# A change to a kernel

A Trainium2 kernel in raw Bass. Each change is traced through the code before it is run; then its result is given, and at the end why.

## The inputs

From the reference program:

~~~python
kernel_name = 'mk_adj_resnorm_d2_adj_r2_a623fd'
_drawn_inputs = setup_inputs
def setup_inputs(seed: int=0):
    np.random.seed(seed)
    _w = jnp.asarray
    def _rec_inputs():
        import jax
        import jax.numpy as jnp
        _gk = jax.random.key(seed)
        x = -0.000929 + 1 * jax.random.normal(jax.random.fold_in(_gk, 1), (8192, 64), jnp.float32)
        _a = jax.random.bernoulli(jax.random.fold_in(_gk, 2), 0.000488281, (8192, 8192))
        _a = jnp.logical_or(_a, jnp.swapaxes(_a, -1, -2))
        _a = jnp.logical_or(_a, jnp.eye(8192, dtype=bool))
        _af = _a.astype(jnp.float32)
        adj = _af
        return (x, adj)
    x, adj = _rec_inputs()
    def _L0_gnn_setup():
        import jax, jax.numpy as jnp
        import numpy as np
        N, D_IN, D_OUT = (8192, 64, 64)
        AVG_DEG = 32.0
        L2_EPS = 1e-12
        key = jax.random.key(seed)
        kx, ka, kw, kb = jax.random.split(key, 4)
        X = jax.random.normal(kx, (N, D_IN), dtype=jnp.float32)
        adj = (jax.random.uniform(ka, (N, N)) < AVG_DEG / N).astype(jnp.float32)
        bound = 1.0 / np.sqrt(2 * D_IN)
        W = jax.random.uniform(kw, (2 * D_IN, D_OUT), dtype=jnp.float32, minval=-bound, maxval=bound)
        b = jax.random.uniform(kb, (D_OUT,), dtype=jnp.float32, minval=-bound, maxval=bound)
        return {'X': X, 'adj': adj, 'W': W, 'b': b}
    _L0_gnn_all = _L0_gnn_setup()
    _L0_gnn_in = {k: v for k, v in _L0_gnn_all.items() if k in ('W', 'b')}
    del _L0_gnn_all
    def _L1_gnn_setup():
        import jax, jax.numpy as jnp
        import numpy as np
        N = 8192
        F = 64
        O = 64
        key = jax.random.key(seed)
        k1, k2, k3 = jax.random.split(key, 3)
        features = jax.random.normal(k1, (N, F), dtype=jnp.float32)
        adj = jax.random.uniform(k2, (N, N), dtype=jnp.float32)
        W = jax.random.normal(k3, (O, 2 * F), dtype=jnp.float32)
        return {'features': features, 'adj': adj, 'W': W}
    _L1_gnn_all = _L1_gnn_setup()
    _L1_gnn_in = {k: v for k, v in _L1_gnn_all.items() if k in ('W',)}
    del _L1_gnn_all
    return {'x': x, 'adj': adj, 'L0_gnn_W': _L0_gnn_in['W'], 'L0_gnn_b': _L0_gnn_in['b'], 'L1_gnn_W': _L1_gnn_in['W']}
def setup_inputs(seed=0):
    import zlib
    import numpy as np
    out = dict(_drawn_inputs(seed))
    spreads = {}
    factors = {'L0_gnn_b': 2.874}
    for name, (base, spread) in spreads.items():
        noise = np.random.default_rng([zlib.crc32(name.encode()), seed]).standard_normal(out[name].shape)
        drawn = base * np.exp(spread * noise) if base else spread * noise
        out[name] = jnp.asarray(drawn.astype(out[name].dtype))
    for name, factor in factors.items():
        out[name] = (out[name] * factor).astype(out[name].dtype)
    return out
~~~

## The kernel

This version passes the check below. Parts that the changes do not touch are left out, as marked.

~~~python
from contextlib import ExitStack
import concourse.bass as bass
from concourse import mybir
F32 = mybir.dt.float32
F16 = mybir.dt.float16
BF16 = mybir.dt.bfloat16
FP8 = mybir.dt.float8e4
U8 = mybir.dt.uint8
U16 = mybir.dt.uint16
U32 = mybir.dt.uint32
I32 = mybir.dt.int32
ALU = mybir.AluOpType
ACT = mybir.ActivationFunctionType
AX_X = mybir.AxisListType.X
N = 8192
F = 64
P = 128
NB = N // P
CH = 2048
NC = N // CH
CB = CH // P
R = 6
BR = 4
NE = NB // BR
START = [0, 12, 20, 28, 36, 44, 52]
LAG = 4
NQ = len(START)
W = 8
HP = 2 * F
XW = HP + 1
GW = HP + XW
PK = P // 8
PKW = PK // 4
TG = 8
NV = NB // TG
VR = 6
BIT4 = 0x40404040
EPS = 1e-5
YS = 2.0 ** 11
GS = 2.0 ** 7
CS = 2 * YS
YSQ_MAX, YSQ_MIN = 1000.0 * YS * YS, 2.0 ** -14 * YS * YS
W_MAX = 7.9
ROUND = 8388608.0
def low(q):
    return max(0, START[q] - LAG)
def seg(slot):
    return max(q for q in range(NQ) if START[q] <= slot)
def row_seg(n):
    return seg(min(n + 1, NB - 1))
TAIL = low(NQ - 1)
WIDTH = [W] * (NQ - 1) + [NB - TAIL]
ROWS = [START[s + 1] - 1 for s in range(NQ - 1)] + [NB]
BASE = [sum(ROWS[t] * WIDTH[t] * PKW for t in range(s)) for s in range(NQ + 1)]
def piece(slot):
    q = seg(slot)
    end = START[q + 1] if q + 1 < NQ else NB
    j, steps = slot - START[q], end - START[q]
    return j * ROWS[q - 1] // steps, (j + 1) * ROWS[q - 1] // steps
PIECE = max(piece(n)[1] - piece(n)[0] for n in range(START[1], NB))
def turn(slot):
    return slot - START[1]
class Links:
    def __init__(self, eng, sem):
        self.eng, self.sem, self.n = eng, sem, 0
    def __call__(self, ins):
        self.n += 1
        ins.then_inc(self.sem, 1)
        self.eng.wait_ge(self.sem, self.n)
class LoopLinks:
    def __init__(self, eng, sem, settle, base):
        self.eng, self.sem, self.settle, self.base, self.n = eng, sem, settle, base, 0
    def __call__(self, ins):
        self.n += 1
        ins.then_inc(self.sem, 1)
        value = self.base + self.n
        if not isinstance(value, int):
            self.eng.compute_val(value)
            self.settle(self.eng)
        self.eng.wait_ge(self.sem, value)
    def at(self, base):
        self.base, self.n = base, 0
def gnn_kernel(nc, x, adj, w0, b0, w1, out):
    ctx = ExitStack()
    with ctx:
        def sb(name, shape, dt):
            return ctx.enter_context(nc.sbuf_tensor(name, shape, dt))
        def ps(name, shape, dt):
            return ctx.enter_context(nc.psum_tensor(name, shape, dt))
        def sem(name):
            return ctx.enter_context(nc.semaphore(name))
        a_in = sb("a_in", [P, R, CH], F32)
        e8 = sb("e8", [P, NC, CH], FP8)
        pk = sb("pk", [P, 2, NB * PK], U8)
        t_sb = sb("t_sb", [P, NB, P], FP8)
        store = sb("store", [P, BASE[NQ]], U32)
        u_sb = sb("u_sb", [P, PIECE * W, P], FP8)
        yg = sb("yg", [P, NB, GW + 1], F16)
        x_sb = sb("x_sb", [P, NB, F], F32)
        acc = sb("acc", [P, NB, F], F32)
        agg = sb("agg", [P, 2, BR, GW], F32)
        half_sum = sb("half_sum", [P, NB, NC], F32)
        junk = sb("junk", [P, 2, CH], U8)
        dcol = sb("dcol", [P, NB], F32)
        ysq = sb("ysq", [P, NB], F32)
        z_sb = sb("z_sb", [P, BR, F], F32)
        r_sb = sb("r_sb", [P, BR, F], F32)
        y_sb = sb("y_sb", [P, BR, F], F32)
        q_sb = sb("q_sb", [P, BR, F], F32)
        h_sb = sb("h_sb", [P, BR, F], F32)
        h_t = sb("h_t", [F, BR, P], F32)
        s_sb = sb("s_sb", [P, BR, F], F32)
        small = sb("small", [P, 8, BR], F32)
        fvar = sb("fvar", [P, 2, NB], F32)
        bad = sb("bad", [P, 4], F32)
        bad_i = sb("bad_i", [1, 1], I32)
        ident = sb("ident", [P, P], F32)
        id8 = sb("id8", [P, P], FP8)
        pow_f = sb("pow_f", [P, PK], F32)
        pow_bf = sb("pow_bf", [P, PK], BF16)
        ones_f = sb("ones_f", [P, P], F32)
        minus_half = sb("minus_half", [P, TG], F32)
        w0_sb = sb("w0_sb", [P, F], F32)
        w1_raw = sb("w1_raw", [F, P], F32)
        w1_sb = sb("w1_sb", [P, F], F32)
        w2_sb = sb("w2_sb", [F, 2 * F], F32)
        b0_sb = sb("b0_sb", [1, F], F32)
        wy_sb = sb("wy_sb", [F + 1, 2 * F], F32)
        g_hi, g_lo = (yg[:, :, i * F:(i + 1) * F] for i in range(2))
        y_hi, y_lo = (yg[:, :, HP + i * F:HP + (i + 1) * F] for i in range(2))
        scratch = store[:, BASE[NQ] - CB * F:BASE[NQ]].bitcast(F32).rearrange("p (b f) -> p b f", f=F)
        v_sb = a_in[:, :, :].rearrange("p c i -> p (c i)").bitcast(FP8).rearrange(
            "p (s b i) -> p s b i", s=VR, i=P)
        o_sb = e8[:, :, :].rearrange("p c i -> p (c i)").bitcast(F32).rearrange("p (s k f) -> p s k f", s=4, f=F)
        sqf = t_sb[:, :, :].rearrange("p b i -> p (b i)").bitcast(F32).rearrange("p (s k f) -> p s k f", s=4, f=F)
        p_ps = ps("p_ps", [P, 2, 512], F32)
        s_ps = ps("s_ps", [P, 2, 512], F32)
        u_ps = ps("u_ps", [P, 2, 512], F32)
        c_ps = ps("c_ps", [P, BR, P], F32)
        z_ps = ps("z_ps", [P, BR, P], F32)
        v_ps = [t[:, :, :].rearrange("p a b -> p (a b)").rearrange("p (k f) -> p k f", f=HP)
                for t in (u_ps, p_ps, s_ps)]
        u_rows = v_ps[0]
        z_flat = z_ps[:, :, :].rearrange("p k i -> p (k i)")
        u_banks = u_ps[:, :, :].rearrange("p a (k i) -> p a k i", i=P)
        xt_ps = [c_ps[:, :, :], u_banks[:, 0, :, :]]
        y_ps = [z_ps[:, :, :], u_banks[:, 1, :, :]]
        s_in = [sem(f"s_in{i}") for i in range(R)]
        s_x = [sem(f"s_x{q}") for q in range(NC)]
        s_w = sem("s_w")
        s_const = sem("s_const")
        s_pow = sem("s_pow")
        s_w1t = sem("s_w1t")
        s_w1 = sem("s_w1")
        s_w2 = sem("s_w2")
        s_wy = sem("s_wy")
        s_xtps = sem("s_xtps")
        s_xt = sem("s_xt")
        s_yps = sem("s_yps")
        s_yhi = sem("s_yhi")
        s_ylo = sem("s_ylo")
        s_e = sem("s_e")
        s_half = sem("s_half")
        s_pps = sem("s_pps")
        s_pk = sem("s_pk")
        s_store = sem("s_store")
        s_t = sem("s_t")
        s_sum = sem("s_sum")
        s_agg = sem("s_agg")
        s_u = sem("s_u")
        s_ups = sem("s_ups")
        s_uadd = sem("s_uadd")
        s_var = sem("s_var")
        s_root = sem("s_root")
        s_hn = sem("s_hn")
        s_htps = sem("s_htps")
        s_ht = sem("s_ht")
        s_gps = sem("s_gps")
        s_ghi = sem("s_ghi")
        s_glo = sem("s_glo")
        s_acc = sem("s_acc")
        s_v = sem("s_v")
        s_vps = sem("s_vps")
        s_vadd = sem("s_vadd")
        s_sq = sem("s_sq")
        s_fvar = sem("s_fvar")
        s_froot = sem("s_froot")
        s_o = sem("s_o")
        s_out = [sem(f"s_out{i}") for i in range(4)]
        s_bad = sem("s_bad")
        s_badps = sem("s_badps")
        s_flag = sem("s_flag")
        s_dve = sem("s_dve")
        s_pool = sem("s_pool")
        out_g = out.rearrange("(g k p) f -> g p k f", k=TG, p=P)
        out_v = out.rearrange("(e k p) f -> e p k f", k=BR, p=P)
        adj_v = adj.rearrange("(n p) c -> n p c", p=P)
        x_v = x.rearrange("(n p) f -> p n f", p=P)
        def words(ap):
            return ap.rearrange("p b i -> p (b i)").bitcast(U32).rearrange("p (b w) -> p b w", w=P // 4)
        pk_w = pk[:, :, :].rearrange("p s i -> p (s i)").bitcast(U32).rearrange("p (s w) -> p s w", s=2)
        def stored(s, row, rows):
            w = WIDTH[s] * PKW
            return store[:, BASE[s] + row * w:BASE[s] + (row + rows) * w]
        def lows(n):
            return low(row_seg(n))
        agg_flat = agg[:, :, :, :].rearrange("p a k f -> p (a k f)")
        hs_flat = half_sum[:, :, :].rearrange("p n c -> p (n c)")
        x_t = agg_flat[0:F + 1, 0:2 * BR * P].rearrange("p (s k i) -> p s k i", s=2, i=P)
        cat, cat_t = (agg_flat[:, i * BR * P:(i + 1) * BR * P].rearrange("p (k f) -> p k f", f=P) for i in range(2))
        nsum = s_sb
        degp1, rdeg2 = (hs_flat[:, i * NB:(i + 1) * NB] for i in range(2))
        g_small = agg_flat[:, 2 * BR * P:2 * BR * P + 8 * BR].rearrange("p (s k) -> p s k", k=BR)
        g_feat = store[:, 0:NB * (F + 1)].bitcast(F32).rearrange("p (n f) -> p n f", f=F + 1)
        g_agg = store[:, NB * (F + 1):2 * NB * (F + 1)].bitcast(F32).rearrange("p (n f) -> p n f", f=F + 1)
        g_t = store[:, 2 * NB * (F + 1):2 * NB * (F + 1) + 2 * BR * P].bitcast(F32).rearrange(
            "p (s b i) -> p s b i", s=2, i=P)
        GQ = NB // BR
        tf_ps = [p_ps[:, i, :].rearrange("p (b i) -> p b i", i=P) for i in range(2)]
        g_x = sem("g_x")
        g_in = [sem(f"g_in{c}") for c in range(NC)]
        g_tps = sem("g_tps")
        g_tsb = sem("g_tsb")
        g_use = sem("g_use")
        g_took = sem("g_took")
        g_ready = sem("g_ready")
# ... lines 227 to 229 left out
        g_zps = sem("g_zps")
        g_z = sem("g_z")
        g_var = sem("g_var")
        g_root = sem("g_root")
        g_o = sem("g_o")
        g_out = sem("g_out")
        def count(eng, value):
            if not isinstance(value, int):
                eng.compute_val(value)
            return value
        def settle(eng):
            eng.wait_ge(s_const, 1)
        def if_bad(eng, general):
            eng.wait_ge(s_flag, 1)
            verdict = eng.value_load(bad_i[0:1, 0:1], min_val=0, max_val=P)
            with eng.If(verdict != 0):
                for i in range(4):
                    eng.wait_ge(s_out[i], 16 * NV // 4)
                general()
        block = ctx.enter_context(nc.Block())
        @block.sync
        def _(sp):
            for n in range(NB):
                for c in range(NC):
                    t = n * NC + c
                    if t >= R:
                        sp.wait_ge(s_e, t - R + 1)
                        sp.wait_ge(s_half, t - R + 1)
                    sp.dma_start(a_in[:, t % R, :], adj_v[n, :, c * CH:(c + 1) * CH]).then_inc(s_in[t % R], 16)
            for g in range(NV):
                sp.wait_ge(s_o, g + 1)
                sp.dma_start(out_g[g, :, :, :], o_sb[:, g % 4, :, :]).then_inc(s_out[g % 4], 16)
            for i in range(4):
                sp.wait_ge(s_out[i], 16 * NV // 4)
            def general_sp():
                sp.sem_inc(g_out, 16)
                for q in range(NC):
                    sp.dma_start(g_feat[:, q * CB:(q + 1) * CB, 0:F], x_v[:, q * CB:(q + 1) * CB, :]).then_inc(g_x, 16)
                for layer in range(2):
                    with sp.Fori(0, NB) as n:
                        for c in range(NC):
                            sp.wait_ge(g_tps, n * GQ + (layer * NB * GQ + 1))
                            sp.dma_start(a_in[:, c, :], adj_v[bass.ds(n, 1), :, c * CH:(c + 1) * CH]
                                         .rearrange("a p c -> (a p) c")).then_inc(g_in[c], 16)
                with sp.Fori(0, NE) as e:
                    sp.wait_ge(g_o, e + 1)
                    sp.dma_start(out_v[bass.ds(e, 1), :, :, :].rearrange("a p k f -> (a p) k f"),
                                 o_sb[:, 0, 0:BR, :]).then_inc(g_out, 16)
                sp.wait_ge(g_out, 16 * NE + 16)
            if_bad(sp, general_sp)
        @block.tensor
        def _(pe):
            def pack_chunk(n, c):
                pe.wait_ge(s_e, n * NC + c + 1)
                if c % 2 == 0 and n:
                    pe.wait_ge(s_pk, (n - 1) * 2 + c // 2 + 1)
                for b in range(CB):
                    at = ((c % 2) * CB + b) * PK
                    last = nc.tensor.matmul(p_ps[:, c // 2, at:at + PK], e8[:, c, b * P:(b + 1) * P],
                                            pow_bf[:, :], start=True, stop=True)
                last.then_inc(s_pps, 1)
            def sum_quarter(n, i):
                if i % 2 == 0:
                    pe.wait_ge(s_t, n * 2 + i // 2 + 1)
                if i == 0 and n >= 2:
                    pe.wait_ge(s_agg, n - 1)
                if n == 0:
                    pe.wait_ge(s_ylo, (i + 1) * NE // NC)
                for b in range(i * CB, (i + 1) * CB):
                    at = 0 if b < lows(n) else HP
                    last = nc.tensor.matmul(s_ps[:, n % 2, at:GW], t_sb[:, b, :], yg[:, b, at:GW],
                                            start=(b == 0), stop=False)
                if i == 3:
                    last = nc.tensor.matmul(s_ps[:, n % 2, HP:GW], id8[:, :], yg[:, n, HP:GW],
                                            start=False, stop=True)
                if i % 2:
                    last.then_inc(s_sum, 1)
            def catch_up(n, part):
                q, (r0, r1) = seg(n), piece(n)
                if part == 0:
                    pe.wait_ge(s_u, turn(n) + 1)
                    if turn(n):
                        pe.wait_ge(s_uadd, turn(n))
                half = (r1 - r0 + 1) // 2
                for r in (range(half), range(half, r1 - r0))[part]:
                    for b in range(W):
                        last = nc.tensor.matmul(u_rows[:, r, :], u_sb[:, r * W + b, :],
                                                yg[:, low(q - 1) + b, 0:HP], start=(b == 0), stop=(b == W - 1))
                    if r == r1 - r0 - 1:
                        last.then_inc(s_ups, 1)
            def transpose_x(g):
                pe.wait_ge(s_x[g * NC // NE], 16)
                if g >= 2:
                    pe.wait_ge(s_xt, g - 1)
                for k in range(BR):
                    last = nc.tensor.transpose(xt_ps[g % 2][0:F, k, :], x_sb[:, g * BR + k, :], ident[:, :])
                last.then_inc(s_xtps, 1)
            def dense_x(g):
                pe.wait_ge(s_xt, g + 1)
                if g >= 2:
                    pe.wait_ge(s_ylo, g - 1)
                for k in range(BR):
                    last = nc.tensor.matmul(y_ps[g % 2][:, k, :], x_t[:, g % 2, k, :], wy_sb[:, :],
                                            start=True, stop=True)
                last.then_inc(s_yps, 1)
            def dense_products(src, w, bias):
                for k in range(BR):
                    last = nc.tensor.matmul(z_flat[:, k * F:(k + 1) * F], src[:, k, :], w[:, :],
                                            start=True, stop=not bias)
                    if bias:
                        last = nc.tensor.matmul(z_flat[:, k * F:(k + 1) * F], ones_f[0:1, :], b0_sb[0:1, :],
                                                start=False, stop=True)
                return last
            def transpose_h(e):
                pe.wait_ge(s_hn, e + 1)
                if e:
                    pe.wait_ge(s_ht, e)
                for k in range(BR):
                    last = nc.tensor.transpose(c_ps[0:F, k, :], h_sb[:, k, :], ident[:, :])
                last.then_inc(s_htps, 1)
            def dense_h(e):
                pe.wait_ge(s_ht, e + 1)
                if e == 0:
                    pe.wait_ge(s_w2, 1)
                else:
                    pe.wait_ge(s_acc, e)
                for k in range(BR):
                    last = nc.tensor.matmul(z_ps[:, k, :], h_t[:, k, :], w2_sb[:, :], start=True, stop=True)
                last.then_inc(s_gps, 1)
            def tail_sums(j):
                pe.wait_ge(s_v, j + 1)
                if j >= 3:
                    pe.wait_ge(s_vadd, j - 2)
                at = TAIL + (j // NV) * W
                for r in range(TG):
                    for b in range(W):
                        last = nc.tensor.matmul(v_ps[j % 3][:, r, :], v_sb[:, j % VR, r * W + b, :],
                                                yg[:, at + b, 0:HP], start=(b == 0), stop=(b == W - 1))
                last.then_inc(s_vps, 1)
            def general_pe():
                for t in (g_tps, g_use, g_catps):
                    pe.sem_inc(t, 1)
                for layer in range(2):
                    w, bias = ((w0_sb, True), (w1_sb, False))[layer]
                    def transpose_group(n, g):
                        if g % (GQ // NC) == 0:
                            pe.wait_ge(g_in[g * NC // GQ], n * 16 + (layer * NB + 1) * 16)
                        if g >= 2:
                            pe.wait_ge(g_tsb, n * GQ + (layer * NB * GQ + g))
                        for b in range(BR):
                            col = (g * BR + b) * P
                            last = nc.tensor.transpose(tf_ps[g % 2][:, b, :],
                                                       a_in[:, col // CH, col % CH:col % CH + P], ident[:, :])
                        last.then_inc(g_tps, 1)
                    pe.wait_ge(g_ready, layer * NE + 1)
                    with pe.Fori(0, NB) as n:
                        pe.wait_ge(g_tsb, n * GQ + (layer * NB * GQ + 1))
                        pe.wait_ge(g_took, n + (layer * NB + 1))
                        transpose_group(n, 0)
                        for g in range(GQ):
                            if g + 1 < GQ:
                                transpose_group(n, g + 1)
                            pe.wait_ge(g_tsb, n * GQ + (layer * NB * GQ + g + 2))
                            for b in range(BR):
                                last = nc.tensor.matmul(s_ps[:, 0, 0:F + 1], g_t[:, g % 2, b, :],
                                                        g_feat[:, g * BR + b, :],
                                                        start=(g == 0 and b == 0), stop=(g == GQ - 1 and b == BR - 1))
                            last.then_inc(g_use, 1)
                    with pe.Fori(0, NE) as e:
                        b = e + layer * NE
                        pe.wait_ge(g_cat, b + 1)
                        for k in range(BR):
                            last = nc.tensor.transpose(c_ps[:, k, :], cat[:, k, :], ident[:, :])
                        last.then_inc(g_catps, 1)
                        pe.wait_ge(g_catt, b + 1)
                        dense_products(cat_t, w, bias).then_inc(g_zps, 1)
            pe.wait_ge(s_const, 1)
            pe.wait_ge(s_pow, 1)
            pe.wait_ge(s_w, 96)
            pe.wait_ge(s_wy, 1)
            nc.tensor.transpose(c_ps[:, 0, 0:F], w1_raw[:, :], ident[0:F, 0:F])
            for i in range(2):
                last = nc.tensor.transpose(c_ps[0:F, 1 + i, 0:F], w1_raw[:, i * F:(i + 1) * F], ident[0:F, 0:F])
            last.then_inc(s_w1t, 1)
            pe.wait_ge(s_w1, 1)
            for n in range(NB):
                e, k = n // BR - 1, n % BR
                if e >= 0 and k == 3:
                    dense_h(e)
                for c in range(NC):
                    pack_chunk(n, c)
                    if n == 1:
                        for g in range(c * NE // NC, (c + 1) * NE // NC):
                            if g == 0:
                                transpose_x(0)
                            if g + 1 < NE:
                                transpose_x(g + 1)
                            dense_x(g)
                    if e >= 0 and (k, c) == (2, 3):
                        transpose_h(e)
                    if n and n == START[seg(n)] and c == (low(seg(n)) - 1) // CB:
                        pe.wait_ge(s_glo, low(seg(n)) // BR)
                    if n:
                        sum_quarter(n - 1, c)
                    if n >= START[1] and c in (1, 2):
                        catch_up(n, c - 1)
            e = NE - 1
            for c in range(NC):
                sum_quarter(NB - 1, c)
            pe.wait_ge(s_agg, NB)
            pe.wait_ge(s_uadd, NB - START[1])
            tail_sums(0)
            tail_sums(1)
            tail_sums(2)
            transpose_h(e)
            tail_sums(3)
            dense_h(e)
            tail_sums(4)
            tail_sums(5)
            tail_sums(6)
            tail_sums(7)
            pe.wait_ge(s_glo, NE)
            for j in range(NV, 2 * NV):
                tail_sums(j)
                if j == NV + 4:
                    pe.wait_ge(s_bad, 1)
                    nc.tensor.matmul(c_ps[0:1, 0, 0:1], bad[:, 0:1], ones_f[:, 0:1], start=True,
                                     stop=True).then_inc(s_badps, 1)
            if_bad(pe, general_pe)
        @block.scalar
        def _(act):
            act.dma_start(w0_sb[:, :], w0[:, :]).then_inc(s_w, 16)
            act.dma_start(w1_raw[:, :], w1[:, :]).then_inc(s_w, 16)
            act.dma_start(b0_sb[0:1, :], b0.unsqueeze(0)).then_inc(s_w, 16)
            for i in range(2):
                act.dma_start(wy_sb[0:F, i * F:(i + 1) * F], w0[i * F:(i + 1) * F, :]).then_inc(s_w, 16)
            act.dma_start(wy_sb[F:F + 1, 0:F], b0.unsqueeze(0)).then_inc(s_w, 16)
            halves = [a_in[:, i, :].bitcast(U16).rearrange("p (b two) -> p b two", two=2)[:, :, 1]
                      for i in range(R)]
            def sum_codes(n, c):
                t = n * NC + c
                act.wait_ge(s_in[t % R], 16 * (t // R + 1))
                if t >= 2:
                    act.wait_ge(s_half, t - 1)
                nc.scalar.activation(junk[:, t % 2, :], halves[t % R], ACT.Copy, scale=1.0 / 128,
                                     accum_out=half_sum[:, n, c:c + 1]).then_inc(s_half, 1)
            def take_packed(n, h):
                act.wait_ge(s_pps, n * NC + 2 * h + 2)
                if n >= 2:
                    act.wait_ge(s_t, (n - 2) * 2 + h + 1)
                    act.wait_ge(s_store, n - 1)
                nc.scalar.copy(pk[:, n % 2, h * 512:(h + 1) * 512], p_ps[:, h, :]).then_inc(s_pk, 1)
            def take_sums(n):
                e, k = n // BR, n % BR
                act.wait_ge(s_sum, n * 2 + 2)
                if k == 0 and e >= 2:
                    act.wait_ge(s_acc, e - 1)
                at = 0 if lows(n) else HP
                nc.scalar.copy(agg[:, e % 2, k, at:GW], s_ps[:, n % 2, at:GW]).then_inc(s_agg, 1)
            def take_h(e):
                act.wait_ge(s_htps, e + 1)
                if e:
                    act.wait_ge(s_gps, e)
                nc.scalar.copy(h_t[:, :, :].rearrange("p k i -> p (k i)"),
                               c_ps[0:F, :, :].rearrange("p k i -> p (k i)")).then_inc(s_ht, 1)
            def take_g(e):
                act.wait_ge(s_gps, e + 1)
                nc.scalar.copy(g_hi[:, e * BR:(e + 1) * BR, :], z_ps[:, :, 0:F]).then_inc(s_ghi, 1)
            def take_xt(g):
                act.wait_ge(s_xtps, g + 1)
                if g >= 2:
                    act.wait_ge(s_yps, g - 1)
                else:
                    act.wait_ge(s_wy, 1)
                nc.scalar.copy(x_t[0:F, g % 2, :, :], xt_ps[g % 2][0:F, :, :]).then_inc(s_xt, 1)
            def take_y(g):
                act.wait_ge(s_yps, g + 1)
                nc.scalar.copy(y_hi[:, g * BR:(g + 1) * BR, :], y_ps[g % 2][:, :, F:2 * F]).then_inc(s_yhi, 1)
            def take_xs(c):
                for g in range(c * NE // NC, (c + 1) * NE // NC):
                    if g == 0:
                        take_xt(0)
                    if g + 1 < NE:
                        take_xt(g + 1)
                    take_y(g)
            def squares(g):
                act.wait_ge(s_vadd, NV + g + 1)
                if g >= 4:
                    act.wait_ge(s_fvar, g - 3)
                nc.scalar.activation(sqf[:, g % 4, :, :], acc[:, g * TG:(g + 1) * TG, :], ACT.Square
                                     ).then_inc(s_sq, 1)
            def finish(g):
                act.wait_ge(s_froot, g + 1)
                if g >= 4:
                    act.wait_ge(s_out[g % 4], 16)
                for k in range(TG):
                    n = g * TG + k
                    last = nc.scalar.activation(o_sb[:, g % 4, k, :], acc[:, n, :], ACT.Copy,
                                                scale=fvar[:, 1, n:n + 1])
                last.then_inc(s_o, 1)
            def general_act():
                act.sem_inc(g_tsb, 1)
                for layer in range(2):
                    with act.Fori(0, NB) as n:
                        for g in range(GQ):
                            act.wait_ge(g_tps, n * GQ + (layer * NB * GQ + g + 2))
                            if g >= 2:
                                act.wait_ge(g_use, n * GQ + (layer * NB * GQ + g))
                            else:
                                act.wait_ge(g_use, n * GQ + (layer * NB * GQ + 1))
                            nc.scalar.copy(g_t[:, g % 2, :, :], tf_ps[g % 2]).then_inc(g_tsb, 1)
                    with act.Fori(0, NE) as e:
                        b = e + layer * NE
                        act.wait_ge(g_catps, b + 2)
                        nc.scalar.copy(cat_t[:, :, :], c_ps[:, :, :]).then_inc(g_catt, 1)
                        act.wait_ge(g_zps, b + 1)
                        nc.scalar.activation(r_sb[:, :, :].rearrange("p k i -> p (k i)"), z_flat[:, 0:BR * F],
                                             ACT.Copy if layer else ACT.Relu).then_inc(g_z, 1)
            act.wait_ge(s_w1t, 1)
            nc.scalar.copy(w1_sb[:, :], c_ps[:, 0, 0:F])
            nc.scalar.copy(w2_sb[:, 0:F], c_ps[0:F, 2, 0:F])
            nc.scalar.copy(w2_sb[:, F:2 * F], c_ps[0:F, 1, 0:F]).then_inc(s_w1, 1)
            for n in range(NB):
                e, k = n // BR - 1, n % BR
                sum_codes(n, 0)
                if n == 1:
                    take_xs(0)
                if e >= 0 and k == 3:
                    take_g(e)
                sum_codes(n, 1)
                if n == 1:
                    take_xs(1)
                if n:
                    take_packed(n - 1, 1)
                if n >= 2:
                    take_sums(n - 2)
                sum_codes(n, 2)
                if n == 1:
                    take_xs(2)
                take_packed(n, 0)
                sum_codes(n, 3)
                if n == 1:
                    take_xs(3)
                if e >= 0 and k == 2:
                    take_h(e)
            e = NE - 1
            take_packed(NB - 1, 1)
            take_sums(NB - 2)
            take_sums(NB - 1)
            take_h(e)
            take_g(e)
            for g in range(NV + 1):
                if g < NV:
                    squares(g)
                if g:
                    finish(g - 1)
            if_bad(act, general_act)
        @block.vector
        def _(dve):
            link = Links(dve, s_dve)
            bc = lambda t, k: t.unsqueeze(2).to_broadcast([P, k, F])
            dve.wait_ge(s_const, 1)
            link(nc.vector.tensor_copy(pow_f[:, :], ident[:, P - PK:P]))
            for g in range(6, -1, -1):
                link(nc.vector.scalar_tensor_tensor(out=pow_f[:, :], in0=pow_f[:, :], scalar=2.0,
                                                    in1=ident[:, g * PK:(g + 1) * PK], op0=ALU.mult, op1=ALU.add))
            nc.vector.tensor_scalar(id8[:, :], ident[:, :], 2.0, None, ALU.mult, saturate=False)
            nc.vector.tensor_copy(pow_bf[:, :], pow_f[:, :]).then_inc(s_pow, 1)
            link(nc.vector.memset(yg[:, :, 2 * HP:GW], YS))
            link(nc.vector.memset(wy_sb[F:F + 1, F:2 * F], 0.0))
            link(nc.vector.memset(x_t[F:F + 1, :, :, :], 1.0))
            dve.wait_ge(s_w, 96)
            nc.vector.tensor_scalar(wy_sb[0:F, F:2 * F], wy_sb[0:F, F:2 * F], YS, None, ALU.mult).then_inc(s_wy, 1)
            def split_y(c):
                for g in range(c * NE // NC, (c + 1) * NE // NC):
                    rows = slice(g * BR, (g + 1) * BR)
                    dve.wait_ge(s_yhi, g + 1)
                    nc.vector.tensor_copy(acc[:, rows, :], y_ps[g % 2][:, :, 0:F])
                    nc.vector.tensor_tensor(y_lo[:, rows, :], y_ps[g % 2][:, :, F:2 * F], y_hi[:, rows, :],
                                            ALU.subtract).then_inc(s_ylo, 1)
            def guard_y(q):
                cols = slice(q * CB, (q + 1) * CB)
                link(nc.vector.tensor_tensor(scratch, y_hi[:, cols, :], y_hi[:, cols, :], ALU.mult))
                link(nc.vector.tensor_reduce(ysq[:, cols], scratch, AX_X, ALU.add))
            def centre_w(w, rows, one):
                if one:
                    link(nc.vector.tensor_tensor(w[0:F, :], w[0:F, :], ident[0:F, 0:F], ALU.add))
                link(nc.vector.tensor_reduce(small[0:rows, 0, 0:1], w, AX_X, ALU.add))
                link(nc.vector.tensor_scalar(small[0:rows, 0, 0:1], small[0:rows, 0, 0:1], 1.0 / F, None, ALU.mult))
                link(nc.vector.tensor_tensor(w, w, small[0:rows, 0, 0:1].to_broadcast([rows, F]), ALU.subtract))
            def weights():
                dve.wait_ge(s_w1, 1)
                centre_w(w1_sb[:, :], P, True)
                centre_w(w2_sb[:, 0:F], F, False)
                centre_w(w2_sb[:, F:2 * F], F, True)
                link(nc.vector.memset(bad[:, 1:2], 0.0))
                link(nc.vector.tensor_tensor(q_sb[0:F, 0, :], w2_sb[:, 0:F], w2_sb[:, 0:F], ALU.mult))
                link(nc.vector.tensor_reduce(bad[0:F, 1:2], q_sb[0:F, 0, :], AX_X, ALU.max))
                link(nc.vector.tensor_scalar(w2_sb[:, 0:F], w2_sb[:, 0:F], GS, None, ALU.mult))
                nc.vector.tensor_scalar(w2_sb[:, F:2 * F], w2_sb[:, F:2 * F], 2 * GS / CS, None,
                                        ALU.mult).then_inc(s_w2, 1)
            def compare(n, c):
                t = n * NC + c
                dve.wait_ge(s_in[t % R], 16 * (t // R + 1))
                if t >= NC:
                    dve.wait_ge(s_pps, t - NC + 1)
                nc.vector.tensor_scalar(e8[:, c, :], a_in[:, t % R, :], 1.0, None, ALU.is_equal,
                                        saturate=False).then_inc(s_e, 1)
            def unpack_planes(plane, src):
                for g in range(8):
                    op, by = (ALU.logical_shift_left, 6 - g) if g < 7 else (ALU.logical_shift_right, 1)
                    ins = nc.vector.tensor_scalar(plane(g), src, by, BIT4, op, ALU.bitwise_and)
                return ins
            def unpack(n, h):
                dve.wait_ge(s_pk, n * 2 + h + 1)
                if n:
                    dve.wait_ge(s_sum, (n - 1) * 2 + h + 1)
                half = slice(h * NB // 2, (h + 1) * NB // 2)
                dst = words(t_sb[:, half, :])
                unpack_planes(lambda g: dst[:, :, g * PKW:(g + 1) * PKW],
                              pk_w[:, n % 2, :].rearrange("p (b w) -> p b w", w=PKW)[:, half, :]).then_inc(s_t, 1)
            def unpack_piece(n):
                q, (r0, r1) = seg(n), piece(n)
                dve.wait_ge(s_store, r1)
                if turn(n):
                    dve.wait_ge(s_ups, turn(n))
                dst = words(u_sb[:, 0:(r1 - r0) * W, :])
                unpack_planes(lambda g: dst[:, :, g * PKW:(g + 1) * PKW],
                              stored(q - 1, r0, r1 - r0).rearrange("p (b w) -> p b w", w=PKW)).then_inc(s_u, 1)
            def add_piece(n):
                r0, r1 = piece(n)
                dve.wait_ge(s_ups, turn(n) + 1)
                dve.wait_ge(s_acc, (r1 - 1) // BR + 1)
                if turn(n):
                    dve.wait_ge(s_uadd, turn(n))
                rows = acc[:, r0:r1, :]
                link(nc.vector.tensor_tensor(rows, u_rows[:, 0:r1 - r0, 0:F], rows, ALU.add))
                nc.vector.tensor_tensor(rows, u_rows[:, 0:r1 - r0, F:HP], rows, ALU.add).then_inc(s_uadd, 1)
# ... lines 668 to 703 left out
            def normalise(e):
                dve.wait_ge(s_root, e * 2 + 2)
                if e:
                    dve.wait_ge(s_htps, e)
                for k in range(BR):
                    ins = nc.vector.tensor_scalar(h_sb[:, k, :], y_sb[:, k, :], small[:, 4, k:k + 1],
                                                  small[:, 6, k:k + 1], ALU.subtract, ALU.mult)
                ins.then_inc(s_hn, 1)
            def low_part(e):
                rows = slice(e * BR, (e + 1) * BR)
                dve.wait_ge(s_ghi, e + 1)
                nc.vector.tensor_tensor(g_lo[:, rows, :], z_ps[:, :, 0:F], g_hi[:, rows, :],
                                        ALU.subtract).then_inc(s_glo, 1)
            def begin_acc(e):
                par = e % 2
# ... lines 719 to 732 left out
            def unpack_tail(j):
                g, i = j % NV, j // NV
                if j >= VR:
                    dve.wait_ge(s_vps, j - VR + 1)
                dst = v_sb[:, j % VR, :, :].rearrange("p b i -> p (b i)").bitcast(U32).rearrange(
                    "p (r b w) -> p r b w", r=TG, w=P // 4)
                src = stored(NQ - 1, g * TG, TG).rearrange("p (r b w) -> p r b w", r=TG, w=PKW)
                unpack_planes(lambda t: dst[:, :, :, t * PKW:(t + 1) * PKW],
                              src[:, :, i * W:(i + 1) * W, :]).then_inc(s_v, 1)
            def add_tail(j):
                dve.wait_ge(s_vps, j + 1)
                if j >= NV:
                    dve.wait_ge(s_vadd, j)
                rows = acc[:, (j % NV) * TG:(j % NV + 1) * TG, :]
                link(nc.vector.tensor_tensor(rows, v_ps[j % 3][:, :, 0:F], rows, ALU.add))
                nc.vector.tensor_tensor(rows, v_ps[j % 3][:, :, F:HP], rows, ALU.add).then_inc(s_vadd, 1)
            def variance(g):
                rows = slice(g * TG, (g + 1) * TG)
                dve.wait_ge(s_sq, g + 1)
                link(nc.vector.tensor_reduce(fvar[:, 1, rows], sqf[:, g % 4, :, :], AX_X, ALU.add))
                nc.vector.scalar_tensor_tensor(out=fvar[:, 1, rows], in0=fvar[:, 1, rows], scalar=1.0 / F,
                                               in1=fvar[:, 0, rows], op0=ALU.mult, op1=ALU.add).then_inc(s_fvar, 1)
# ... lines 755 to 774 left out
            for n in range(NB):
# ... lines 776 to 779 left out
                if n:
                    unpack(n - 1, 0)
                if n > START[1]:
                    add_piece(n - 1)
                if e >= 0 and k == 2:
                    residual(e)
                compare(n, 1)
                if n == 1:
                    split_y(1)
                if n >= START[1]:
                    unpack_piece(n)
                if e >= 0 and k == 3:
                    low_part(e)
                    begin_acc(e)
# ... lines 794 to 796 left out
                if n:
                    unpack(n - 1, 1)
                if e >= 0 and k == 1:
                    layer1(e)
                if e >= 0 and k == 2:
                    normalise(e)
                compare(n, 3)
# ... lines 804 to 860 left out
                def mean1_steps(total, deg, rows, scale):
                    gl(nc.vector.tensor_scalar(degp1[:, bass.ds(rows, BR)], deg, scale, 1.0, ALU.mult, ALU.add))
                    gl(nc.vector.reciprocal(rdeg2[:, bass.ds(rows, BR)], degp1[:, bass.ds(rows, BR)]))
                    gl(nc.vector.tensor_scalar(sm[:, 1, :], degp1[:, bass.ds(rows, BR)], 1.0, None, ALU.max))
                    gl(nc.vector.reciprocal(sm[:, 2, :], sm[:, 1, :]))
                    gl(nc.vector.scalar_tensor_tensor(out=nsum[:, :, :], in0=total, scalar=scale,
                                                      in1=cat[:, :, 0:F], op0=ALU.mult, op1=ALU.add))
                    return nc.vector.tensor_tensor(cat[:, :, F:2 * F], nsum[:, :, :], bc(sm[:, 2, :], BR), ALU.mult)
                def centre(src):
                    gl(nc.vector.tensor_reduce(sm[:, 5, :], src, AX_X, ALU.add))
                    gl(nc.vector.tensor_scalar(sm[:, 5, :], sm[:, 5, :], 1.0 / F, None, ALU.mult))
                    gl(nc.vector.tensor_tensor(y_sb[:, :, :], src, bc(sm[:, 5, :], BR), ALU.subtract))
                def variances(y):
                    gl(nc.vector.tensor_tensor(q_sb[:, :, :], y, y, ALU.mult))
                    gl(nc.vector.tensor_reduce(sm[:, 6, :], q_sb[:, :, :], AX_X, ALU.add))
                    nc.vector.tensor_scalar(sm[:, 6, :], sm[:, 6, :], 1.0 / F, EPS, ALU.mult,
                                            ALU.add).then_inc(g_var, 1)
# ... lines 878 to 931 left out
        def _(pool):
# ... lines 933 to 938 left out
            for q in range(NC):
                pool.dma_start(x_sb[:, q * CB:(q + 1) * CB, :], x_v[:, q * CB:(q + 1) * CB, :]).then_inc(s_x[q], 16)
            def root(i, e):
                pool.wait_ge(s_var, e * 2 + i + 1)
                src, dst = ((1, 2), (5, 6))[i]
                nc.gpsimd.tensor_tensor(small[:, dst, :], small[:, src, :], minus_half[:, 0:BR],
                                        ALU.pow).then_inc(s_root, 1)
            def keep(n):
                pool.wait_ge(s_pk, n * 2 + 2)
                for s in range(row_seg(n), NQ):
                    at = low(s) * PKW
                    ins = nc.gpsimd.tensor_copy(stored(s, n, 1), pk_w[:, n % 2, at:at + WIDTH[s] * PKW])
                ins.then_inc(s_store, 1)
            def final_root(g):
                pool.wait_ge(s_fvar, g + 1)
                rows = slice(g * TG, (g + 1) * TG)
                nc.gpsimd.tensor_tensor(fvar[:, 1, rows], fvar[:, 1, rows], minus_half[:, :],
                                        ALU.pow).then_inc(s_froot, 1)
            def general_pool():
                def g_root_step(i, value):
                    pool.wait_ge(g_var, value)
                    src, dst = ((3, 4), (6, 7))[i]
                    nc.gpsimd.tensor_tensor(g_small[:, dst, :], g_small[:, src, :], minus_half[:, 0:BR],
                                            ALU.pow).then_inc(g_root, 1)
                with pool.Fori(0, NE) as e:
                    g_root_step(0, e * 2 + 1)
                    g_root_step(1, e * 2 + 2)
                with pool.Fori(0, NE) as e:
                    g_root_step(1, e + (2 * NE + 1))
            for n in range(NB):
                e, k = n // BR - 1, n % BR
                if e >= 0 and k == 2:
                    root(1, e)
                if n:
                    keep(n - 1)
                if e >= 0 and k == 1:
                    root(0, e)
            keep(NB - 1)
# ... lines 977 to 981 left out
def kernel(**inputs):
# ... lines 983 to 988 left out
    for name in ("x", "adj", "L0_gnn_W", "L0_gnn_b", "L1_gnn_W"):
        a = _np.ascontiguousarray(inputs[name])
        arrays[f"in_{name}"] = a
        args.append(nc.dram_tensor(f"in_{name}", a.shape, _mybir.dt.from_np(a.dtype), kind="ExternalInput").ap())
    res = nc.dram_tensor("out_h", (N, F), _mybir.dt.float32, kind="ExternalOutput").ap()
# ... lines 994 to 997 left out
~~~

## The check

Each version is built for the chip and then run in the instruction-level simulator with its race detector on. The run must end, and the outputs must be finite and agree with the reference within bounds. A version can fail by a data race, a semaphore race, a deadlock, NaN or inf, wrong values, a read of memory that it has not written, or a refusal by the build. The simulator fills memory that was never written with NaN and refuses most reads of bytes that still belong to an earlier tile.

## Change 1, to the kernel above

~~~diff
--- before.py
+++ after.py
@@ -22,8 +22,8 @@
 R = 6
 BR = 4
 NE = NB // BR
-START = [0, 12, 20, 28, 36, 44, 52]
-LAG = 4
+START = [0, 11, 19, 27, 35, 43, 51]
+LAG = 3
 NQ = len(START)
 W = 8
 HP = 2 * F
@@ -427,10 +427,13 @@
                             dense_x(g)
                     if e >= 0 and (k, c) == (2, 3):
                         transpose_h(e)
-                    if n and n == START[seg(n)] and c == (low(seg(n)) - 1) // CB:
+                    begins, last_b = n and n == START[seg(n)], low(seg(n)) - 1
+                    if begins and c < 2 and c == last_b // CB:
                         pe.wait_ge(s_glo, low(seg(n)) // BR)
                     if n:
                         sum_quarter(n - 1, c)
+                    if begins and c == 1 and last_b // CB >= 2:
+                        pe.wait_ge(s_glo, low(seg(n)) // BR)
                     if n >= START[1] and c in (1, 2):
                         catch_up(n, c - 1)
             e = NE - 1
~~~

### Trace

1. The diff, in order.
- `START = [0, 11, 19, 27, 35, 43, 51]`, `LAG = 3`: alters `low`, `ROWS`, `BASE`, the size of `store`, `piece`, `PIECE` and `turn`, hence `u_sb`, the rows in `u_ps`, and the values awaited on `s_u`, `s_ups`, `s_uadd`, `s_store` and `s_acc`.
- In the PE loop, `begins, last_b` are computed. The `s_glo` wait before `sum_quarter` is kept for c < 2; for `last_b // CB >= 2` it moves to after `sum_quarter(n - 1, 1)`.

2. Constants. `low` gives 0, 8, 16, 24, 32, 40, 48, as before, so `TAIL` is 48 and the widths are 8 six times, then 16. `ROWS` is 10, 18, 26, 34, 42, 50, 64. `BASE[6]` = 180 * 32 = 5760 words and `BASE[7]` = 5760 + 64 * 64 = 9856, against 10048 before. `store` shrinks.

3. Do the views of `store` still fit? `g_t` ends at 2 * 64 * 65 + 2 * 4 * 128 = 9344, at most 9856. `scratch` covers 8832 to 9856, which is row 48 onward of the last segment. Before it also began at row 48. Row 48 is kept after `s_pk` reaches 98, reached through e8 compares long after the y work. The views fit.

4. Does each stored segment cover the rows that read it? Row 9 has `seg(10)` = 0, so it writes segments 0 to 6; row 10 has `seg(11)` = 1 and writes 1 to 6. Segment 0 thus has rows 0..9, matching `ROWS[0]` = 10. Row 49 is the last in segment 5, matching 50. Row 10 sums g blocks 0..7 and gets 8..47 from segments 1 to 5 and 48..63 from the tail: every block once.

5. Piece sizes. q=1 has 10 rows over 8 slots: slot 11 is (0, 1), slot 18 is (8, 10). q=5 has 42 over 8: j=3 is (15, 21), six rows. q=6 has 50 over 13: slot 51 is (0, 3), slot 63 is (46, 50). `PIECE` is 6, within the 8 rows of `u_rows`. No piece is empty, so `s_ups` gets one increment per slot: 53 in all, equal to `NB - START[1]`. `add_piece` for slots 11 to 62 gives 52; the last call falls in left-out lines.

6. `s_acc` waits in `add_piece`. Slot 18 needs (10-1)//4+1 = 3, from `begin_acc(2)` in slot 15. Slot 50 needs 11, from slot 47. Slot 63 needs 13, from slot 55. All precede on the DVE queue.

7. Can the wait in slot 11 deadlock? The g blocks 4..7 are now made in this very slot. PE issues `dense_h(1)` before the c loop (n=11, k=3), then `pack_chunk(11, 0)`, then waits for `s_glo` >= 2. ACT runs `sum_codes(11, 0)`, then `take_g(1)` on `s_gps` >= 2, already issued. DVE runs `unpack(10, 0)` (`s_sum` >= 19, PE slot 10; `s_pk` >= 21, ACT slot 10), `compare(11, 1)` (`s_pps` >= 42, PE slot 10), `unpack_piece(11)` (`s_store` >= 1), then `low_part(1)`. Nothing there needs PE work behind the wait. It closes.

8. Later boundaries. Slot 19 waits for 4 at c=0; `add_piece(18)` needs `s_ups` >= 8, all PE slot 18. Slots 27 and 35 have last_b 23 and 31 and wait at c=1 for 6 and 8; `unpack(26, 0)` needs `s_sum` >= 51, from slot 26. In slot 51 the wait for 12 stands after `sum_quarter(50, 1)`; `low_part(11)` sits in DVE slot 51 before chunk 2. `unpack_piece(51)` needs `s_ups` >= 40, from slot 50. No cycle.

9. Does any g read precede its wait? Slot 43: quarters 0 and 1 of row 42 read blocks 0..31, covered by `s_glo` >= 8 from slot 35. Quarter 2 reads 32..39, and `catch_up(43, 0)` reads `yg` blocks 32..39; both follow the new wait for 10. Slot 51 is alike: `s_glo` >= 12 precedes blocks 40..47. In slot 27 quarter 0 reads 0..15, covered by 4; quarter 1 reads 16..23 after the wait for 6. `low_part` waits `s_ghi`, so g_hi is covered as well.

10. First `catch_up` overwrites `u_ps`, used for x in slot 1. `s_u` >= 1 follows `split_y` on DVE, which waited on `s_yhi`; `s_xt` was awaited in `dense_x`. Ordered.

11. The mixed group 8..11 now has g sums in rows 10 and 11, not only 11. `take_sums` follows `lows(n)`; `begin_acc`, which must match, is partly left out, as are `layer1` and `residual`. Nothing printed shows a mismatch.

12. Forecast: a pass. The riskiest access is `catch_up(43, 0)` and `catch_up(51, 0)` reading g blocks finished in the same slot; `if begins and c == 1 and last_b // CB >= 2: pe.wait_ge(s_glo, ...)` closes it. The remaining doubt is the unseen part of `begin_acc`.

Verdict before the run: it passes the check (chance of passing: 90 in 100).

### Result

The version passed the check. It also gave the right result on a Trainium2 chip.

## Why change 1 passed

A near version failed with a data race:

~~~text
RaceCondition: Single-core race (core 0)
READ(yg) without proper synchronization with prior op WRITE(yg) which is Activation instruction #360, but this READ is only synchronized with Activation instructions through #358.
Prior Instruction I-14328 : ACT TensorCopy wait:S[s_gps]>=10 out=[dt.float16@yg_set+9288:[[16512, 128], [258, 4], [1, 64]]] in=[dt.float32@z_ps_set:[[512, 128], [128, 4], [1, 64]]]  update:S[s_ghi]++1
[cut]
~~~

From that version to this one:

~~~diff
--- before.py
+++ after.py
@@ -428,8 +428,11 @@
                     if e >= 0 and (k, c) == (2, 3):
                         transpose_h(e)
-                    if n and n == START[seg(n)] and c == (low(seg(n)) - 1) // CB:
+                    begins, last_b = n and n == START[seg(n)], low(seg(n)) - 1
+                    if begins and c < 2 and c == last_b // CB:
                         pe.wait_ge(s_glo, low(seg(n)) // BR)
                     if n:
                         sum_quarter(n - 1, c)
+                    if begins and c == 1 and last_b // CB >= 2:
+                        pe.wait_ge(s_glo, low(seg(n)) // BR)
                     if n >= START[1] and c in (1, 2):
                         catch_up(n, c - 1)
~~~

The riskiest place is slot 43. There `catch_up(43, 0)` runs at c = 1 and reads `yg` blocks 32..39 (`low(4)` = 32, W = 8), while g group 9, blocks 36..39, is made in the same slot. The line that keeps it right is the added `if begins and c == 1 and last_b // CB >= 2: pe.wait_ge(s_glo, ...)`, which waits for 10 first. `low_part(9)` waits `s_ghi` >= 10, so g_hi is covered too.

The near version waited only at `c == (low(seg(n)) - 1) // CB`, which is 39 // 16 = 2, after that `catch_up`. Its message fits: the write waits `S[s_gps]>=10`, so it is `take_g(9)`, and offset 9288 = 36 * 258 is block 36. The reader is cut from the message; likely it is `catch_up(43, 0)`.

With START 44 and LAG 4 the wait was also at c = 2. There, `catch_up` waited on `s_u` from `unpack_piece(44)`, which DVE issues after `low_part(9)` of slot 43. At 43, `unpack_piece(43)` stands before `low_part(9)`, so `s_u` no longer covers it.

The rule comes from the skill's overview, and the message shows the checker applying it: engines are ordered only through semaphores.

The trace in hindsight. The forecast was right. Step 9 decided it: in slot 43 quarter 2 and `catch_up(43, 0)` "both follow the new wait for 10". One step is partly false: step 1 lists `low`, `PIECE` and hence `u_sb` among what the constants alter, but `low` gives the same values (as step 2 says) and `PIECE` is 6 before and after, so `u_sb` keeps its size. The forecast does not rest on it. Step 5 rested on left-out lines for the last `add_piece`, steps 7 and 8 partly on the left-out DVE lines of the slot loop, and step 11 on `begin_acc`, `layer1` and `residual`. The pass settles for the checker that the wait in the same slot does not deadlock and that the row 10 handling agrees with the left-out code. The chip run gave the right result as well.

To carry over. When a segment start moves into the slot that makes its last inputs, check every reader in that slot, not only the one beside the wait, and ask whether a semaphore that used to be raised after the producer is now raised before it.
